# A change to a kernel

A Trainium2 kernel in raw Bass. Each change is traced through the code before it is run; then its result is given, and at the end why.

## The inputs

From the reference program:

~~~python
kernel_name = 'mk_xattn_ffn_d1_seqx_r8_c887e4'
~~~

The reference program's inputs, by name, type and shape:

~~~text
x: float32 [8, 256, 256]
ctx_2048: float32 [8, 1601, 256]
L0_xattn_context_lens: int32 [1]
L0_xattn_Wq: float32 [256, 256]
L0_xattn_bq: float32 [256]
L0_xattn_gq: float32 [256]
L0_xattn_Wk: float32 [256, 256]
L0_xattn_bk: float32 [256]
L0_xattn_gk: float32 [256]
L0_xattn_Wv: float32 [256, 256]
L0_xattn_bv: float32 [256]
L0_xattn_Wk_img: float32 [256, 256]
L0_xattn_bk_img: float32 [256]
L0_xattn_gk_img: float32 [256]
L0_xattn_Wv_img: float32 [256, 256]
L0_xattn_bv_img: float32 [256]
L0_xattn_Wo: float32 [256, 256]
L0_xattn_bo: float32 [256]
L0_ffn_gate_weight: float32 [64, 256]
L0_ffn_inv_mapping: int32 [8, 8]
L0_ffn_mask_up_W: float32 [8, 256, 8]
L0_ffn_gate_W: float32 [8, 176, 256]
L0_ffn_gate_qa: float32 [8, 8, 8, 256]
L0_ffn_gate_qb: float32 [8, 8, 176, 8]
L0_ffn_gate_scale: float32 [8, 176]
L0_ffn_up_W: float32 [8, 176, 256]
L0_ffn_up_qa: float32 [8, 8, 8, 256]
L0_ffn_up_qb: float32 [8, 8, 176, 8]
L0_ffn_up_scale: float32 [8, 176]
L0_ffn_down_W: float32 [8, 256, 176]
L0_ffn_down_qa: float32 [8, 8, 8, 176]
L0_ffn_down_qb: float32 [8, 8, 256, 8]
L0_ffn_down_scale: float32 [8, 256]
L0_ffn_sh_gate_W: float32 [352, 256]
L0_ffn_sh_up_W: float32 [352, 256]
L0_ffn_sh_down_W: float32 [256, 352]
~~~

## The kernel

This version passes the check below. Parts that the changes do not touch are left out, as marked.

~~~python
from contextlib import ExitStack
import numpy as np
import concourse.bass as bass
from concourse import mybir
F32 = mybir.dt.float32
BF16 = mybir.dt.bfloat16
I32 = mybir.dt.int32
ALU = mybir.AluOpType
ACT = mybir.ActivationFunctionType
AX = mybir.AxisListType.X
P = 128
B, SQ, D = 8, 256, 256
HEADS, HD = 16, 16
IMG, CTX = 257, 1601
TXT = CTX - IMG
NT_ALL = -(-CTX // P)
NT_SHORT = 4
SHORT_LEN = NT_SHORT * P - IMG
MIXED = IMG // P
S_ALL = NT_ALL + 1
QT = SQ // P
TOK = B * SQ
NTOK = TOK // P
SPLIT = 6 * HD
EXTRA = P - SPLIT
NEG = -float(2.0 ** 100)
FAR = float(2.0 ** 40)
GRP = 4
EXPERTS, SLOTS, RANK, TOPK = 8, 8, 8, 6
INTER, SHARED = 176, 352
I2 = INTER - P
E_ALL = EXPERTS * SLOTS
CH = 512
NCH = TOK // CH
CT = CH // P
EPS_LN, EPS_RMS = 1e-5, 1e-6
MAGIC = 0x5F3759DF
W1C = 4 * P
WR = E_ALL + EXPERTS
SH_T = [(0, P), (P, P), (2 * P, SHARED - 2 * P)]
class Chain:
    def __init__(self, eng, sem):
        self.eng, self.sem, self.n = eng, sem, 0
    def did(self, ins):
        ins.then_inc(self.sem, 1)
        self.n += 1
        return self.n
    def need(self, n):
        self.eng.wait_ge(self.sem, n)
    def link(self, ins):
        self.need(self.did(ins))
def clear(nc, sems):
    with nc.Block() as block:
        @block.gpsimd
        def _(pool):
            for s in sems:
                pool.sem_clear(s)
def rsqrt(dve, c, y, v, t):
    vi, yi = v.bitcast(I32), y.bitcast(I32)
    c.link(dve.tensor_scalar(yi, vi, 1, None, ALU.logical_shift_right))
    c.link(dve.tensor_scalar(yi, yi, -1.0, float(MAGIC), ALU.mult, ALU.add))
    for _ in range(4):
        c.link(dve.scalar_tensor_tensor(t, v, -0.5, y, ALU.mult, ALU.mult))
        c.link(dve.tensor_tensor(t, t, y, ALU.mult))
        c.link(dve.scalar_tensor_tensor(y, t, 1.5, y, ALU.add, ALU.mult))
def spread(ap, at, n):
    ap = ap.unsqueeze(at)
    shape = list(ap.shape)
    shape[at] = n
    return ap.broadcast_to(shape)
def attention(nc, g, NT, tag):
    S = NT + 1
    chunks = [list(range(c, min(c + 4, NT))) for c in range(0, NT, 4)]
    NC = len(chunks)
    kind = [0 if k < MIXED else 1 if k == MIXED else 2 for k in range(NT)]
    W = NT * P
    bank, x1 = g["bank"], g["x1"]
    with ExitStack() as ctx:
        def sb(n, s, d=F32):
            return ctx.enter_context(nc.sbuf_tensor(f"{n}_{tag}", s, d))
        sems = []
        def sem(n):
            sems.append(ctx.enter_context(nc.semaphore(f"{n}_{tag}")))
            return sems[-1]
        KT = sb("KT", [P, HEADS, W], BF16)
        QX = sb("QX", [P, HEADS, SQ], BF16)
        Vx = sb("Vx", [P, S, HEADS, 2 * HD])
        Kst = sb("Kst", [P, 4 * HEADS, SPLIT], BF16)
        Qst = sb("Qst", [P, QT * HEADS, SPLIT], BF16)
        M6 = sb("M6", [P, QT * HEADS, EXTRA], BF16)
        KV = sb("KV", [P, NT, 2 * D])
        ctxT = sb("ctxT", [P, S, 2, P])
        xb = sb("xb", [P, QT, D])
        xn = sb("xn", [P, QT, D])
        xnT = sb("xnT", [P, 2, SQ])
        q = sb("q", [P, QT, D])
        junk = sb("junk", [P, D])
        bn = sb("bn", [P, QT, 6])
        mv = sb("mv", [P, QT, 2])
        ms = sb("ms", [P, QT + NT])
        rs = sb("rs", [P, QT + NT])
        tmp = sb("tmp", [P, QT + NT])
        mx = sb("mx", [P, QT * HEADS, 2])
        mxt = sb("mxt", [P, QT * HEADS, NC])
        PT = sb("PT", [P, 2 if NT == NT_SHORT else 1, GRP, 4, SQ])
        PB = PT.shape[1]
        Osb = sb("Osb", [P, 2 * SQ])
        rden = sb("rden", [P, 4, GRP])
        att = sb("att", [P, QT, D])
        at1 = sb("at1", [P, QT, GRP, HD])
        at2 = sb("at2", [P, QT, GRP, HD])
        attT = sb("attT", [P, 2, SQ])
        kz = sb("kz", [P, NT])
        idf, idb = g["idf"], g["idb"]
        dvc, acc, plc = sem("dvc"), sem("acc"), sem("plc")
        loaded = sem("loaded")
        with ExitStack() as sctx:
            krow = sctx.enter_context(nc.sbuf_tensor(f"krow_{tag}", [P, W], F32))
            lenf = sctx.enter_context(nc.sbuf_tensor(f"lenf_{tag}", [P, 1], F32))
            flag = sctx.enter_context(nc.sbuf_tensor(f"flag_{tag}", [P, 1], F32))
            with nc.Block() as block:
                @block.sync
                def _(sp):
                    sp.dma_start(krow[SPLIT:P, :], g["key_rows"][:, 0:W]).then_inc(loaded, 16)
                @block.vector
                def _(dve):
                    c = Chain(dve, dvc)
                    c.did(dve.memset(QX[:], 0.0))
                    c.did(dve.memset(M6[:], 0.0))
                    c.did(dve.memset(Vx[:], 0.0))
                    c.link(dve.tensor_copy(lenf[:], g["len"][:]))
                    c.link(dve.tensor_scalar(flag[:], lenf[:], 1.0, None, ALU.is_ge))
                    c.did(dve.memset(M6[:, :, 0:1], 1.0))
                    c.did(dve.memset(QX[SPLIT:SPLIT + 1, :, :], 1.0))
                    for s in range(S):
                        c.did(dve.tensor_scalar(Vx[:, s, :, HD:2 * HD], Vx[:, s, :, HD:2 * HD],
                                                g["vmask"][:, s:s + 1], None, ALU.add))
                    c.did(dve.scalar_tensor_tensor(kz[:], g["is_txt"][:, 0:NT], flag[:, 0:1],
                                                   g["is_img"][:, 0:NT], ALU.mult, ALU.add))
                    dve.wait_ge(loaded, 16)
                    m = krow[SPLIT:SPLIT + 1, :]
                    c.link(dve.tensor_scalar(m, m, lenf[SPLIT:SPLIT + 1, 0:1], NEG, ALU.is_ge, ALU.mult))
                    c.link(dve.tensor_scalar(m, m, flag[SPLIT:SPLIT + 1, 0:1], None, ALU.mult))
                    c.link(dve.tensor_copy(KT[SPLIT:P, :, :], spread(krow[SPLIT:P, :], 1, HEADS)))
            clear(nc, sems)
        full = [sem("bank6_full"), sem("bank7_full")]
        free = [sem("bank6_free"), sem("bank7_free")]
        x_in, ctx_in = sem("x_in"), sem("ctx_in")
        xn_done = sem("xn_done")
        kn_done, qn_done = sem("kn_done"), sem("qn_done")
        v_done = sem("v_done")
        k1_done, k2_done, k3_done = sem("k1_done"), sem("k2_done"), sem("k3_done")
        r1_done, r2_done = sem("r1_done"), sem("r2_done")
        m_done = sem("m_done")
        m5_full, m5_free = sem("bank5_full"), sem("bank5_free")
        st_full, st_free = sem("st_full"), sem("st_free")
        p_used, o_copied = sem("p_used"), sem("o_copied")
        att_done = sem("att_done")
# ... lines 159 to 164 left out
        def take(eng, u):
            j = at[u]
            if j >= 2:
                eng.wait_ge(free[j % 2], j // 2)
            return bank(6 + j % 2)
        def see(eng, u):
            j = at[u]
            eng.wait_ge(full[j % 2], j // 2 + 1)
            return bank(6 + j % 2)
        def copied(eng, u):
            j = at[u]
            eng.wait_ge(free[j % 2], j // 2 + 1)
        def evac_engine(u):
            return "act" if u[0] in ("kt", "qt") and at[u] % 2 else "dve"
        n_chunk_k = lambda ci: len(chunks[ci])
        with nc.Fori(0, B) as b:
            with nc.Block() as block:
                @block.sync
                def _(sp):
                    sp.dma_start(xb[:], g["x"][bass.ds(b, 1)].rearrange("o (t p) d -> p (o t) d", p=P)).then_inc(x_in, 16)
                    sp.dma_start(ctxT[:], g["ctxT"][bass.ds(b, 1), :, 0:S * 2 * P]
                                 .rearrange("o p (s k n) -> p (o s) k n", s=S, k=2)).then_inc(ctx_in, 16)
                @block.gpsimd
                def _(pool):
                    c = Chain(pool, plc)
                    cp = lambda o, i: pool.tensor_scalar(o, i, 1.0, 0.0, ALU.mult, ALU.add)
                    for k in range(NT):
                        copied(pool, ("kv", k))
                        v = KV[:, k, D:2 * D].rearrange("p (h d) -> p h d", d=HD)
                        for s in ([k] if k < MIXED else [k, k + 1] if k == MIXED else [k + 1]):
                            pool.tensor_scalar(Vx[:, s, :, 0:HD], v, g["vmask"][:, s:s + 1], 0.0,
                                               ALU.mult, ALU.add).then_inc(v_done, 1)
                    for ci in range(-1, NC):
                        n = QT if ci < 0 else len(chunks[ci])
                        st = Qst if ci < 0 else Kst
                        src = (q[:] if ci < 0 else KV[:, chunks[ci][0]:chunks[ci][0] + n, 0:D])
                        rows = st[:, 0:n * HEADS, :].rearrange("p a (j d) -> p a j d", d=HD)
                        src = src.rearrange("p t (h d) -> p t h d", d=HD)
                        where2 = [1, 4] if ci < 0 else [3, 4]
                        where3 = [2] if ci < 0 else [5]
                        pool.wait_ge(r1_done, ci + 2)
                        for j in where2:
                            ins = cp(rows[:, :, j, :].rearrange("p (t h) d -> p t h d", h=HEADS), src)
                        ins.then_inc(k2_done, 1)
                        pool.wait_ge(r2_done, ci + 2)
                        for j in where3:
                            ins = cp(rows[:, :, j, :].rearrange("p (t h) d -> p t h d", h=HEADS), src)
                        ins.then_inc(k3_done, 1)
                @block.scalar
                def _(act):
                    copied(act, ("q",))
                    for i in range(QT):
                        act.activation(junk[:], q[:, i, :], ACT.Square, accum_out=ms[:, i:i + 1]).then_inc(acc, 1)
                        act.wait_ge(acc, i + 1)
                    for k in range(NT):
                        copied(act, ("kv", k))
                        act.activation(junk[:], KV[:, k, 0:D], ACT.Square,
                                       accum_out=ms[:, QT + k:QT + k + 1]).then_inc(acc, 1)
                        act.wait_ge(acc, QT + k + 1)
                    for ci in range(-1, NC):
                        n = QT if ci < 0 else len(chunks[ci])
                        st = Qst if ci < 0 else Kst
                        src = (q[:] if ci < 0 else KV[:, chunks[ci][0]:chunks[ci][0] + n, 0:D])
                        rows = st[:, 0:n * HEADS, :].rearrange("p a (j d) -> p a j d", d=HD)
                        src = src.rearrange("p t (h d) -> p t h d", d=HD)
                        act.wait_ge(qn_done if ci < 0 else kn_done, 1)
                        if ci > 0:
                            see(act, ("kt", ci - 1, HEADS // 2 - 1))
                        for j in ([0, 3, 5] if ci < 0 else [0, 1, 2]):
                            ins = act.activation(rows[:, :, j, :].rearrange("p (t h) d -> p t h d", h=HEADS), src, ACT.Copy)
                        ins.then_inc(k1_done, 1)
                        if ci >= 0:
                            for hp in range(HEADS // 2):
                                u = ("kt", ci, hp)
                                if evac_engine(u) == "act":
                                    src_b = see(act, u).bitcast(BF16)
                                    w = n * P
                                    act.activation(KT[0:SPLIT, 2 * hp:2 * hp + 2, ci * 4 * P:ci * 4 * P + w],
                                                   src_b[0:SPLIT, 0:2 * w].rearrange("p (h n) -> p h n", h=2),
                                                   ACT.Copy).then_inc(free[at[u] % 2], 1)
                    for hq in range(HEADS // 4):
                        u = ("qt", hq)
                        if evac_engine(u) == "act":
                            act.activation(QX[0:SPLIT, 4 * hq:4 * hq + 4, :],
                                           see(act, u).bitcast(BF16)[0:SPLIT, :].rearrange("p (h n) -> p h n", h=4),
                                           ACT.Copy).then_inc(free[at[u] % 2], 1)
                    n = 0
                    for gr in range(HEADS // GRP):
                        for ci in range(NC):
                            unit = gr * NC + ci
                            if unit >= PB:
                                act.wait_ge(p_used, unit - PB + 1)
                            for i in range(GRP):
                                act.wait_ge(st_full, n + 1)
                                w = len(chunks[ci]) * SQ
                                act.activation(PT[:, unit % PB, i, 0:len(chunks[ci]), :].rearrange("p k n -> p (k n)"),
                                               g["pair"](n % 2)[:, 0:w], ACT.Exp).then_inc(st_free, 1)
                                n += 1
                        act.wait_ge(p_used, (gr + 1) * NC)
                        if gr:
                            act.wait_ge(m5_full, 1 + gr)
                        act.activation(Osb[:], bank(4), ACT.Copy).then_inc(o_copied, 1)
# ... lines 267 to 282 left out
                    dve.tensor_copy(xnT[:].rearrange("p k n -> p (k n)"), see(dve, ("xn",))).then_inc(free[0], 1)
# ... lines 284 to 380 left out
                def _(pe):
# ... lines 382 to 443 left out
                    pe.wait_ge(m5_free, 1)
                    pe.wait_ge(v_done, S)
                    n = 0
                    for gr in range(HEADS // GRP):
                        if gr:
                            pe.wait_ge(o_copied, gr)
                        for ci in range(NC):
                            for i in range(GRP):
                                h = gr * GRP + i
                                if n >= 2:
                                    pe.wait_ge(st_free, n - 1)
                                for kk, k in enumerate(chunks[ci]):
                                    ins = pe.matmul(g["pair"](n % 2)[:, kk * SQ:(kk + 1) * SQ],
                                                    KT[:, h, k * P:(k + 1) * P], QX[:, h, :], start=True, stop=True)
                                ins.then_inc(st_full, 1)
                                n += 1
                            pe.wait_ge(st_free, n)
                            for kk, k in enumerate(chunks[ci]):
                                for s in ([k] if k < MIXED else [k, k + 1] if k == MIXED else [k + 1]):
                                    txt = s > MIXED
                                    first, last = s in (0, MIXED + 1), s in (MIXED, S - 1)
                                    for i in range(GRP):
                                        ins = pe.matmul(bank(4)[32 * i:32 * i + 32, SQ * txt:SQ * txt + SQ],
                                                        Vx[:, s, gr * GRP + i, :], PT[:, (gr * NC + ci) % PB, i, kk, :],
                                                        start=first, stop=last)
                            ins.then_inc(p_used, 1)
                        pe.wait_ge(o_copied, gr + 1)
                        pe.wait_ge(m5_free, gr + 1)
                        for i in range(4):
                            ins = pe.transpose(bank(5)[:, i * P:(i + 1) * P], Osb[:, i * P:(i + 1) * P], idf[:])
                        ins.then_inc(m5_full, 1)
                    pe.wait_ge(att_done, HEADS // GRP)
                    pe.wait_ge(m5_free, 5)
                    for k in range(2):
                        for i in range(QT):
                            ins = pe.transpose(bank(5)[:, k * SQ + i * P:k * SQ + (i + 1) * P],
                                               att[:, i, k * P:(k + 1) * P], idf[:])
                    ins.then_inc(m5_full, 1)
                    pe.wait_ge(m5_free, 6)
                    for i in range(QT):
                        for k in range(2):
                            ins = pe.matmul(bank(5)[:, i * D:(i + 1) * D], attT[:, k, i * P:(i + 1) * P], g["wo"][:, k, :],
                                            start=(k == 0), stop=(k == 1))
                    ins.then_inc(m5_full, 1)
            clear(nc, sems)
def routing(nc, g, ctx0):
    bank, x1, xT = g["bank"], g["x1"], g["xT"]
    with ExitStack() as ctx:
        def sb(n, s, d=F32):
            return ctx.enter_context(nc.sbuf_tensor(n, s, d))
        sems = []
        def sem(n):
            sems.append(ctx.enter_context(nc.semaphore(n)))
            return sems[-1]
        bn = sb("r_bn", [P, CT, 6])
        mv = sb("r_mv", [P, CT, 2])
        ms = sb("r_ms", [P, CT])
        rs = sb("r_rs", [P, CT])
        tmp = sb("r_tmp", [P, CT])
        xn = sb("r_xn", [P, CT, D])
        xTc = sb("r_xTc", [P, 2, CH])
        gw = sb("r_gw", [P, 2, E_ALL])
        pick = sb("r_pick", [E_ALL + 2, E_ALL])
        inv = sb("r_inv", [E_ALL + 2, E_ALL], I32)
        sc = sb("r_sc", [P, CT, E_ALL + 2])
        m1 = sb("r_m1", [P, CT, 1])
        s1 = sb("r_s1", [P, CT, 1])
        top = sb("r_top", [P, CT, 8])
        left = sb("r_left", [P, CT, E_ALL + 2])
        wdT = sb("r_wdT", [E_ALL + 2, CH])
        fl = sb("r_fl", [P, CT * EXPERTS, SLOTS])
        fm = sb("r_fm", [P, CT * EXPERTS, SLOTS])
        m8 = sb("r_m8", [P, CT * EXPERTS, 1])
        s8 = sb("r_s8", [P, CT * EXPERTS, 1])
        pk = sb("r_pk", [P, CT, WR])
        wTs = sb("r_wTs", [WR, CH])
        w_in, dvc = sem("r_w_in"), sem("r_dvc")
        with nc.Block() as block:
            @block.sync
            def _(sp):
                sp.dma_start(gw[:], g["gate_wT"]).then_inc(w_in, 16)
                sp.dma_start(inv[:], g["inv"].partition_broadcast(E_ALL + 2)).then_inc(w_in, 16)
            @block.vector
            def _(dve):
                c = Chain(dve, dvc)
                c.did(dve.memset(sc[:], 4.0))
                dve.wait_ge(w_in, 32)
                c.link(dve.tensor_copy(pick[:], inv[:]))
                c.link(dve.tensor_scalar(pick[:], pick[:], g["row"][0:E_ALL + 2, 0:1], None, ALU.is_equal))
        clear(nc, sems)
        full, dv, pe_s, ac = sem("r_full"), sem("r_dv"), sem("r_pe"), sem("r_ac")
        xn_d, xT_d, e_in, wd_d, wdT_d, pk_d, wT_d, out_d, ed = [sem(f"r_s{i}") for i in range(9)]
        with nc.Fori(0, NCH) as ch:
            with nc.Block() as block:
                @block.vector
                def _(dve):
                    c = Chain(dve, dvc)
                    xin = lambda i: x1[:, bass.ds(ch * CT + i, 1), :].rearrange("p o d -> p (o d)")
                    for i in range(CT):
                        c.did(dve.bn_stats(bn[:, i, :], xin(i)))
                    c.need(c.n)
                    for i in range(CT):
                        c.did(dve.bn_aggr(mv[:, i, :], bn[:, i, :]))
                    c.need(c.n)
                    c.link(dve.tensor_scalar(ms[:], mv[:, :, 1], EPS_LN, None, ALU.add))
                    rsqrt(dve, c, rs[:], ms[:], tmp[:])
                    for i in range(CT):
                        ins = dve.tensor_scalar(xn[:, i, :], xin(i), mv[:, i, 0:1], rs[:, i:i + 1],
                                                ALU.subtract, ALU.mult)
                    ins.then_inc(xn_d, 1)
                    for k in range(2):
                        dve.wait_ge(pe_s, k + 1)
                        dve.tensor_copy(xTc[:, k, :], bank(k)).then_inc(xT_d, 1)
                    dve.wait_ge(pe_s, 3)
                    lg = bank(2)[:, 0:CT * E_ALL].rearrange("p (t e) -> p t e", t=CT)
                    sc_ = sc[:, :, 0:E_ALL]
                    c.link(dve.tensor_reduce(m1[:], lg, AX, ALU.max))
                    dve.tensor_tensor(sc_, lg, m1[:].broadcast_to([P, CT, E_ALL]), ALU.subtract).then_inc(e_in, 1)
                    dve.wait_ge(ac, 1)
                    c.link(dve.tensor_reduce(s1[:], sc_, AX, ALU.add))
                    c.link(dve.reciprocal(s1[:], s1[:]))
                    c.link(dve.tensor_tensor(sc_, sc_, s1[:].broadcast_to([P, CT, E_ALL]), ALU.mult))
                    for i in range(CT):
                        c.did(dve.max(top[:, i, :], sc[:, i, :]))
                    c.need(c.n)
                    for i in range(CT):
                        c.did(dve.match_replace(left[:, i, :], top[:, i, :], sc[:, i, :], 0.0))
                    c.need(c.n)
                    dve.tensor_tensor(left[:], sc[:], left[:], ALU.subtract).then_inc(wd_d, 1)
                    dve.wait_ge(pe_s, 4)
                    dve.tensor_copy(wdT[:], bank(3)[0:E_ALL + 2, :]).then_inc(wdT_d, 1)
                    dve.wait_ge(pe_s, 5)
                    c.link(dve.tensor_copy(fl[:].rearrange("p a k -> p (a k)"), bank(4)[:, 0:CT * E_ALL]))
                    c.link(dve.tensor_scalar(fm[:], fl[:], 0.0, -1e9, ALU.is_equal, ALU.mult))
                    c.link(dve.tensor_tensor(fm[:], fm[:], fl[:], ALU.add))
                    c.link(dve.tensor_reduce(m8[:], fm[:], AX, ALU.max))
                    dve.tensor_tensor(fm[:], fm[:], m8[:].broadcast_to([P, CT * EXPERTS, SLOTS]),
                                      ALU.subtract).then_inc(e_in, 1)
                    c.link(dve.tensor_reduce(pk[:, :, E_ALL:WR].rearrange("p t e -> p t e"),
                                             fl[:].rearrange("p (t e) k -> p t e k", t=CT), AX, ALU.add))
                    dve.wait_ge(ac, 2)
                    c.link(dve.tensor_reduce(s8[:], fm[:], AX, ALU.add))
                    c.link(dve.reciprocal(s8[:], s8[:]))
                    dve.tensor_tensor(pk[:, :, 0:E_ALL].rearrange("p t (e k) -> p t e k", k=SLOTS),
                                      fm[:].rearrange("p (t e) k -> p t e k", t=CT),
                                      s8[:].rearrange("p (t e) o -> p t e o", t=CT).broadcast_to([P, CT, EXPERTS, SLOTS]),
                                      ALU.mult).then_inc(pk_d, 1)
                    dve.wait_ge(pe_s, 6)
                    dve.tensor_copy(wTs[:], bank(5)[0:WR, :]).then_inc(wT_d, 1)
                @block.scalar
                def _(act):
                    act.wait_ge(xT_d, 2)
                    act.activation(xT[:, :, bass.ds(ch * CH, CH)], xTc[:], ACT.Copy)
                    act.wait_ge(e_in, 1)
                    act.activation(sc[:, :, 0:E_ALL], sc[:, :, 0:E_ALL], ACT.Exp).then_inc(ac, 1)
                    act.wait_ge(e_in, 2)
                    act.activation(fm[:], fm[:], ACT.Exp).then_inc(ac, 1)
                @block.tensor
                def _(pe):
                    pe.wait_ge(xn_d, 1)
                    for k in range(2):
                        for i in range(CT):
                            ins = pe.transpose(bank(k)[:, i * P:(i + 1) * P], xn[:, i, k * P:(k + 1) * P], g["idf"][:])
                        ins.then_inc(pe_s, 1)
                    pe.wait_ge(xT_d, 2)
                    for i in range(CT):
                        for k in range(2):
                            ins = pe.matmul(bank(2)[:, i * E_ALL:(i + 1) * E_ALL], xTc[:, k, i * P:(i + 1) * P], gw[:, k, :],
                                            start=(k == 0), stop=(k == 1))
                    ins.then_inc(pe_s, 1)
                    pe.wait_ge(wd_d, 1)
                    for i in range(CT):
                        ins = pe.transpose(bank(3)[0:E_ALL + 2, i * P:(i + 1) * P], left[:, i, :], g["idf"][:])
                    ins.then_inc(pe_s, 1)
                    pe.wait_ge(wdT_d, 1)
                    for i in range(CT):
                        ins = pe.matmul(bank(4)[:, i * E_ALL:(i + 1) * E_ALL], wdT[:, i * P:(i + 1) * P], pick[:],
                                        start=True, stop=True)
                    ins.then_inc(pe_s, 1)
                    pe.wait_ge(pk_d, 1)
                    for i in range(CT):
                        ins = pe.transpose(bank(5)[0:WR, i * P:(i + 1) * P], pk[:, i, :], g["idf"][:])
                    ins.then_inc(pe_s, 1)
                @block.sync
                def _(sp):
                    sp.wait_ge(wT_d, 1)
                    sp.dma_start(g["wT_dram"][:, bass.ds(ch * CH, CH)], wTs[:]).then_inc(out_d, 16)
                    sp.wait_ge(out_d, 16)
            clear(nc, sems)
def experts(nc, g):
    bank, x1, xT = g["bank"], g["x1"], g["xT"]
    with ExitStack() as ctx:
        def sb(n, s, d=F32):
            return ctx.enter_context(nc.sbuf_tensor(n, s, d))
        sems = []
        def sem(n):
            sems.append(ctx.enter_context(nc.semaphore(n)))
            return sems[-1]
        W1 = sb("W1", [P, 2, W1C])
        MU = sb("MU", [P, 2, WR])
        WM = sb("WM", [WR, W1C])
        QB = sb("QB", [P, 3 * P])
        QS = sb("QS", [P, 3 * P])
        DW = sb("DW", [P, 2, D])
        DA = sb("DA", [P, 2, E_ALL])
        DB = sb("DB", [E_ALL, D])
        DS = sb("DS", [E_ALL, D])
        wT = sb("wT", [WR, TOK])
        WB = sb("WB", [P, TOK])
        SB = sb("SB", [P, TOK])
        aw = sb("aw", [P, CH])
        sg = sb("sg", [P, 2, CH])
        hh = sb("hh", [P, 2, CH])
        dw = sb("dw", [E_ALL, CH])
        w_in, wb_in, dvc, plc, wt_in = sem("w_in"), sem("wb_in"), sem("e_dvc"), sem("e_plc"), sem("wt_in")
        wm_full, wm_done, q_done = sem("wm_full"), sem("wm_done"), sem("qb_done")
        a_full, aw_done, g_full, sg_done, sgs_done, h_done = [sem(f"e_s{i}") for i in range(6)]
        d_full, dw_done, y_full, y_done = [sem(f"e_t{i}") for i in range(4)]
        SHW = sb("SHW", [P, 2, 2 * SHARED])
        SHD = sb("SHD", [P, 3, D])
        shh = sb("shh", [P, 3, CH])
        with nc.Block() as block:
            @block.sync
            def _(sp):
                sp.dma_start(SHW[:], g["sh_up_gateT"]).then_inc(w_in, 16)
                sp.dma_start(SHD[:], g["sh_downT"]).then_inc(w_in, 16)
                sp.dma_start(wT[:], g["wT_dram"]).then_inc(wt_in, 16)
                sp.wait_ge(wt_in, 16)
            @block.tensor
            def _(pe):
                pe.wait_ge(w_in, 32)
                for ch in range(NCH):
                    cols = slice(ch * CH, (ch + 1) * CH)
                    for i, (m, w) in enumerate(SH_T):
                        n = 3 * ch + i
                        if n:
                            pe.wait_ge(h_done, n)
                        for j in range(2):
                            for k in range(2):
                                ins = pe.matmul(bank(j)[0:w, :], SHW[:, k, j * SHARED + m:j * SHARED + m + w],
                                                xT[:, k, cols], start=(k == 0), stop=(k == 1))
                        ins.then_inc(g_full, 1)
                    pe.wait_ge(h_done, 3 * ch + 3)
                    if ch:
                        pe.wait_ge(y_done, ch)
                    for i in range(CT):
                        for j, (m, w) in enumerate(SH_T):
                            ins = pe.matmul(bank(2 + i // 2)[:, (i % 2) * D:(i % 2 + 1) * D], shh[0:w, j, i * P:(i + 1) * P],
                                            SHD[0:w, j, :], start=(j == 0), stop=(j == 2))
                    ins.then_inc(y_full, 1)
            @block.scalar
            def _(act):
                for n in range(3 * NCH):
                    w = SH_T[n % 3][1]
                    act.wait_ge(g_full, n + 1)
                    if n:
                        act.wait_ge(h_done, n)
                    act.activation(sg[0:w, 0, :], bank(0)[0:w, :], ACT.Silu).then_inc(sg_done, 1)
            @block.vector
            def _(dve):
                for ch in range(NCH):
                    for i, (m, w) in enumerate(SH_T):
                        n = 3 * ch + i
                        dve.wait_ge(sg_done, n + 1)
                        if ch and i == 0:
                            dve.wait_ge(y_full, ch)
                        dve.tensor_tensor(shh[0:w, i, :], bank(1)[0:w, :], sg[0:w, 0, :], ALU.mult).then_inc(h_done, 1)
                    dve.wait_ge(y_full, ch + 1)
                    xs = x1[:, ch * CT:(ch + 1) * CT, :].rearrange("p t d -> p (t d)")
                    dve.tensor_tensor(xs, xs, g["pair"](1), ALU.add).then_inc(y_done, 1)
        clear(nc, sems)
        with nc.Fori(0, EXPERTS) as f:
            with nc.Block() as block:
                @block.sync
                def _(sp):
                    one = bass.ds(f, 1)
                    for dst, name in ((W1[:], "w1T"), (MU[:], "muP")):
                        sp.dma_start(dst, g[name][one].rearrange("o p k n -> p (o k) n")).then_inc(w_in, 16)
                    sp.dma_start(QB[:], g["qbT"][one].rearrange("o p n -> p (o n)")).then_inc(w_in, 16)
                    sp.dma_start(QS[:], g["up_gate_scale"][one].rearrange("o n -> (o n)").partition_broadcast(P)).then_inc(w_in, 16)
                    for dst, name in ((DW[:], "downT"), (DA[:], "down_qaT")):
                        sp.dma_start(dst, g[name][one].rearrange("o p k n -> p (o k) n")).then_inc(w_in, 16)
                    sp.dma_start(DB[:], g["down_qbT"][one].rearrange("o p n -> p (o n)")).then_inc(w_in, 16)
                    sp.dma_start(DS[:], g["down_scale"][one].rearrange("o n -> (o n)").partition_broadcast(E_ALL)).then_inc(w_in, 16)
                    wk = g["wT_dram"][bass.ds(f * SLOTS, SLOTS), :]
                    for s in range(2):
                        sp.dma_start(WB[s * E_ALL:(s + 1) * E_ALL, :], spread(wk, 1, RANK)).then_inc(wb_in, 16)
                    sp.dma_start(SB[:], g["wT_dram"][bass.ds(f + E_ALL, 1), :].rearrange("o n -> (o n)").partition_broadcast(P)).then_inc(wb_in, 16)
                @block.gpsimd
                def _(pool):
                    pool.wait_ge(w_in, 128)
                    pool.tensor_tensor(QB[:], QB[:], QS[:], ALU.mult).then_inc(q_done, 1)
                    pool.tensor_tensor(DB[:], DB[:], DS[:], ALU.mult).then_inc(q_done, 1)
                    pool.wait_ge(wb_in, 48)
                    for n in range(NCH):
                        cols = slice(n * CH, (n + 1) * CH)
                        for j, w in ((0, P), (1, I2)):
                            pool.wait_ge(sg_done, 2 * n + j + 1)
                            if n + j:
                                pool.wait_ge(sgs_done, 2 * n + j)
                            pool.tensor_tensor(sg[64 * j:64 * j + w, j, :], sg[64 * j:64 * j + w, j, :],
                                               SB[64 * j:64 * j + w, cols], ALU.mult).then_inc(sgs_done, 1)
                @block.tensor
                def _(pe):
                    pe.wait_ge(w_in, 128)
                    for k in range(2):
                        ins = pe.matmul(bank(0)[0:WR, :], MU[:, k, :], W1[:, k, :], start=(k == 0), stop=(k == 1))
                    ins.then_inc(wm_full, 1)
                    pe.wait_ge(wm_done, 1)
                    pe.wait_ge(q_done, 2)
                    for n in range(NCH):
                        cols = slice(n * CH, (n + 1) * CH)
                        x_ = lambda k: xT[:, k, cols]
                        if n:
                            pe.wait_ge(aw_done, n)
                        o = bank(0)
                        for k in range(2):
                            pe.matmul(o, W1[:, k, 3 * P:4 * P], x_(k), start=(k == 0), stop=False)
                        pe.matmul(o, WM[:, 3 * P:4 * P], wT[:, cols], start=False, stop=True).then_inc(a_full, 1)
                        if n:
                            pe.wait_ge(h_done, 2 * n)
                        for i in range(3):
                            o = bank(1 + i)
                            for k in range(2):
                                pe.matmul(o, W1[:, k, i * P:(i + 1) * P], x_(k), start=(k == 0), stop=False)
                            pe.matmul(o, WM[:, i * P:(i + 1) * P], wT[:, cols], start=False, stop=False)
                        pe.wait_ge(aw_done, n + 1)
                        for i in range(3):
                            pe.matmul(bank(1 + i), QB[:, i * P:(i + 1) * P], aw[:], start=False, stop=True
                                      ).then_inc(g_full, 1)
                        pe.wait_ge(h_done, 2 * n + 2)
                        if n:
                            pe.wait_ge(dw_done, n)
                        for j, w in ((0, P), (1, I2)):
                            ins = pe.matmul(bank(4)[0:E_ALL, :], DA[0:w, j, :], hh[0:w, j, :], start=(j == 0), stop=(j == 1))
                        ins.then_inc(d_full, 1)
                        if n:
                            pe.wait_ge(y_done, n)
                        for i in range(CT):
                            o = bank(6 + i // 2)[:, (i % 2) * D:(i % 2 + 1) * D]
                            for j, w in ((0, P), (1, I2)):
                                pe.matmul(o, hh[0:w, j, i * P:(i + 1) * P], DW[0:w, j, :], start=(j == 0 and i % 2 == 0),
                                          stop=False, skip_group_check=True)
                        pe.wait_ge(dw_done, n + 1)
                        for i in range(CT):
                            ins = pe.matmul(bank(6 + i // 2)[:, (i % 2) * D:(i % 2 + 1) * D], dw[:, i * P:(i + 1) * P],
                                            DB[:], start=False, stop=True, skip_group_check=True)
                        ins.then_inc(y_full, 1)
                @block.scalar
                def _(act):
                    for n in range(NCH):
                        act.wait_ge(g_full, 3 * n + 3)
                        if n:
                            act.wait_ge(h_done, 2 * n)
                        act.activation(sg[:, 0, :], bank(1), ACT.Silu).then_inc(sg_done, 1)
                        act.activation(sg[64:64 + I2, 1, :], bank(3)[0:I2, :], ACT.Silu).then_inc(sg_done, 1)
                @block.vector
                def _(dve):
                    dve.wait_ge(wm_full, 1)
                    dve.tensor_copy(WM[:], bank(0)[0:WR, :]).then_inc(wm_done, 1)
                    dve.wait_ge(wb_in, 48)
                    for n in range(NCH):
                        cols = slice(n * CH, (n + 1) * CH)
                        dve.wait_ge(a_full, n + 1)
                        if n:
                            dve.wait_ge(g_full, 3 * n)
                        dve.tensor_tensor(aw[:], bank(0), WB[:, cols], ALU.mult).then_inc(aw_done, 1)
                        dve.wait_ge(sgs_done, 2 * n + 1)
                        if n:
                            dve.wait_ge(y_full, n)
                        dve.tensor_tensor(hh[:, 0, :], bank(2), sg[:, 0, :], ALU.mult).then_inc(h_done, 1)
                        dve.wait_ge(sgs_done, 2 * n + 2)
                        dve.tensor_tensor(hh[0:I2, 1, :], bank(3)[64:64 + I2, :], sg[64:64 + I2, 1, :], ALU.mult
                                          ).then_inc(h_done, 1)
                        dve.wait_ge(d_full, n + 1)
                        dve.tensor_tensor(dw[:], bank(4)[0:E_ALL, :], WB[0:E_ALL, cols], ALU.mult).then_inc(dw_done, 1)
                        dve.wait_ge(y_full, n + 1)
                        xs = x1[:, n * CT:(n + 1) * CT, :].rearrange("p t d -> p (t d)")
                        dve.tensor_tensor(xs, xs, g["pair"](3), ALU.add).then_inc(y_done, 1)
            clear(nc, sems)
def build(nc, a, out):
    g = dict(a)
    with ExitStack() as ctx:
        def sb(n, s, d=F32):
            return ctx.enter_context(nc.sbuf_tensor(n, s, d))
        psum = ctx.enter_context(nc.psum_tensor("psum", [P, 8, 512], F32))
        g["bank"] = lambda n: psum[:, n, :]
        g["pair"] = lambda n: psum[:, 2 * n:2 * n + 2, :].rearrange("p a n -> p (a n)")
        g["wT_dram"] = nc.dram_tensor("wT_dram", (WR, TOK), F32).ap()
        g["x1"] = sb("x1", [P, NTOK, D])
        idf, idb, row = sb("idf", [P, P]), sb("idb", [P, P], BF16), sb("row", [P, 1])
        g.update(idf=idf, idb=idb, row=row)
        loaded, cast, stored = [ctx.enter_context(nc.semaphore(n)) for n in ("c_loaded", "c_cast", "stored")]
        with ExitStack() as actx:
            ab = lambda n, s, d=F32: actx.enter_context(nc.sbuf_tensor(n, s, d))
            wq, wkv, wo = ab("wq", [P, 2, D]), ab("wkv", [P, 2, 2, 2 * D]), ab("wo", [P, 2, D])
            bq, gq, bo = ab("bq", [P, D]), ab("gq", [P, D]), ab("bo", [P, D])
            bkv, gk = ab("bkv", [P, 3, 2 * D]), ab("gk", [P, 3, D])
            vmask, is_img, is_txt = ab("vmask", [P, S_ALL]), ab("is_img", [P, NT_ALL]), ab("is_txt", [P, NT_ALL])
            ln = ab("ln", [P, 1], I32)
            pairs = [(idf[:], a["ident"]), (row[:], a["row_no"]), (wq[:], a["wqT"]), (wkv[:], a["wkvT"]), (wo[:], a["woT"]),
                     (bq[:], a["bq"].partition_broadcast(P)), (gq[:], a["gq"].partition_broadcast(P)),
                     (bo[:], a["bo"].partition_broadcast(P)), (vmask[:], a["vmask"]), (is_img[:], a["is_img"]),
                     (is_txt[:], a["is_txt"]), (ln[:], a["lens"].partition_broadcast(P))]
            for k, (lo, hi, which) in enumerate(((0, P, 0), (0, P, 1), (0, P, 1))):
                pairs.append((bkv[:, k, :], a["bkv"][which].partition_broadcast(P)))
                pairs.append((gk[:, k, :], a["gk"][which].partition_broadcast(P)))
            with nc.Block() as block:
                @block.sync
                def _(sp):
                    for dst, src in pairs:
                        sp.dma_start(dst, src).then_inc(loaded, 16)
                    sp.wait_ge(loaded, 16 * len(pairs))
                    sp.dma_start(bkv[0:1, 1, :], a["bkv"][0:1]).then_inc(stored, 16)
                    sp.dma_start(gk[0:1, 1, :], a["gk"][0:1]).then_inc(stored, 16)
                    sp.wait_ge(stored, 32)
                @block.vector
                def _(dve):
                    dve.wait_ge(loaded, 16 * len(pairs))
                    dve.tensor_copy(idb[:], idf[:]).then_inc(cast, 1)
            clear(nc, [loaded, cast, stored])
            g.update(wq=wq, wkv=wkv, wo=wo, bq=bq, gq=gq, bo=bo, bkv=bkv, gk=gk, vmask=vmask, is_img=is_img,
                     is_txt=is_txt, len=ln)
            if PATH == "both":
                n = nc.values_load(ln[0:1, 0:1], min_val=-(1 << 31), max_val=(1 << 31) - 1)
                raise NotImplementedError
            attention(nc, g, NT_SHORT if PATH == "short" else NT_ALL, PATH)
        with ExitStack() as ectx:
            g["xT"] = ectx.enter_context(nc.sbuf_tensor("xT", [P, 2, TOK], F32))
            routing(nc, g, ctx)
            experts(nc, g)
        with nc.Block() as block:
            @block.sync
            def _(sp):
                sp.dma_start(out.rearrange("b (t p) d -> p (b t) d", p=P), g["x1"][:]).then_inc(stored, 16)
                sp.wait_ge(stored, 16)
PATH = "short"
def lay_out(i):
    f = lambda n: np.ascontiguousarray(i[n])
    z = lambda *s: np.zeros(s, np.float32)
    halves = lambda w: np.ascontiguousarray(w.reshape(w.shape[:-2] + (w.shape[-2] // P, P, w.shape[-1])).swapaxes(-3, -2))
    o = {"x": f("x")}
    c = f("ctx_2048").transpose(0, 2, 1)
    slots = z(B, D, S_ALL, P)
    for k in range(NT_ALL):
        part = c[:, :, k * P:(k + 1) * P]
        if k == MIXED:
            slots[:, :, k, 0:1] = part[:, :, 0:1]
            slots[:, :, k + 1, 1:] = part[:, :, 1:]
        else:
            slots[:, :, k + (k > MIXED), 0:part.shape[2]] = part
    o["ctxT"] = np.ascontiguousarray(slots.reshape(B, 2, P, S_ALL, P).transpose(0, 2, 3, 1, 4)).reshape(B, P, -1)
    L = "L0_xattn_"
    o["wqT"], o["woT"] = halves(f(L + "Wq")), halves(f(L + "Wo"))
    wkv = np.stack([np.concatenate([f(L + "Wk_img"), f(L + "Wv_img")], 1), np.concatenate([f(L + "Wk"), f(L + "Wv")], 1)])
# ... lines 899 to 916 left out
    E = "L0_ffn_"
# ... lines 918 to 939 left out
    def pad(w, rows):
        p = z(w.shape[0], rows, w.shape[2])
        p[:, 0:w.shape[1]] = w
        return halves(p)
# ... lines 944 to 950 left out
def kernel(**inputs):
    import concourse.bacc as bacc
    from concourse.bass_utils import run_bass_kernel_spmd
    nc = bacc.Bacc("TRN2", target_bir_lowering=False, num_devices=1)
    arrays = {f"in_{k}": v for k, v in lay_out(inputs).items()}
    a = {k[3:]: nc.dram_tensor(k, v.shape, mybir.dt.from_np(v.dtype), kind="ExternalInput").ap() for k, v in arrays.items()}
    out = nc.dram_tensor("out", (B, SQ, D), F32, kind="ExternalOutput").ap()
    build(nc, a, out)
    return run_bass_kernel_spmd(nc, [arrays], core_ids=[0]).results[0]["out"]
~~~

## The check

Each version is built for the chip and then run in the instruction-level simulator with its race detector on. The run must end, and the outputs must be finite and agree with the reference within bounds. A version can fail by a data race, a semaphore race, a deadlock, NaN or inf, wrong values, a read of memory that it has not written, or a refusal by the build. The simulator fills memory that was never written with NaN and refuses most reads of bytes that still belong to an earlier tile. The race detector takes semaphore waits and drains, with what follows from them, as order. Queue order serves between TensorE's matmuls and transposes, except in the row-tile case below; on another engine it does not order a compute instruction's write after an earlier compute instruction's read, whatever the distance. It also counts as data races, when nothing orders them, two engines on one PSUM bank and 32-partition quadrant, reads included; two matmuls from different row tiles of one tiling mode into one bank and quadrant; and two Pool instructions in which different Q7 cores both read or both write the same 16 partitions, the cores being counted from each operand's start partition. A wait on an engine's compute instruction covers its earlier compute instructions. Most reads of SBUF or PSUM bytes last written under another tensor's name are refused, padding included.

## Change 1, to the kernel above

~~~diff
--- before.py
+++ after.py
@@ -38,6 +38,14 @@
 W1C = 4 * P
 WR = E_ALL + EXPERTS
 SH_T = [(0, P), (P, P), (2 * P, SHARED - 2 * P)]
+SEMAPHORES = (
+    "dvc", "acc", "plc", "loaded", "bank6_full", "bank7_full", "bank6_free", "bank7_free", "x_in", "ctx_in",
+    "xn_done", "kn_done", "qn_done", "v_done", "k1_done", "k2_done", "k3_done", "r1_done", "r2_done",
+    "m_done", "bank5_full", "bank5_free", "st_full", "st_free", "p_used", "o_copied", "att_done", "r_w_in",
+    "r_dvc", "r_pe", "r_ac", "r_xn", "r_xT", "r_exp_in", "r_wd", "r_wdT", "r_packed", "r_wT", "r_out", "w_in",
+    "wb_in", "e_dvc", "e_plc", "wt_in", "wm_full", "wm_done", "qb_done", "a_full", "aw_done", "g_full",
+    "sg_done", "sgs_done", "h_done", "d_full", "dw_done", "y_full", "y_done",
+)
 class Chain:
     def __init__(self, eng, sem):
         self.eng, self.sem, self.n = eng, sem, 0
@@ -80,7 +88,7 @@
             return ctx.enter_context(nc.sbuf_tensor(f"{n}_{tag}", s, d))
         sems = []
         def sem(n):
-            sems.append(ctx.enter_context(nc.semaphore(f"{n}_{tag}")))
+            sems.append(g["sems"][n])
             return sems[-1]
         KT = sb("KT", [P, HEADS, W], BF16)
         QX = sb("QX", [P, HEADS, SQ], BF16)
@@ -89,7 +97,6 @@
         Qst = sb("Qst", [P, QT * HEADS, SPLIT], BF16)
         M6 = sb("M6", [P, QT * HEADS, EXTRA], BF16)
         KV = sb("KV", [P, NT, 2 * D])
-        ctxT = sb("ctxT", [P, S, 2, P])
         xb = sb("xb", [P, QT, D])
         xn = sb("xn", [P, QT, D])
         xnT = sb("xnT", [P, 2, SQ])
@@ -104,24 +111,35 @@
         mxt = sb("mxt", [P, QT * HEADS, NC])
         PT = sb("PT", [P, 2 if NT == NT_SHORT else 1, GRP, 4, SQ])
         PB = PT.shape[1]
+        ctxT = (sb("ctxT", [P, S, 2, P]) if NT == NT_SHORT else
+                PT[:].rearrange("p a i k n -> p (a i k n)")[:, 0:S * 2 * P].rearrange("p (s k n) -> p s k n", s=S, k=2))
         Osb = sb("Osb", [P, 2 * SQ])
         rden = sb("rden", [P, 4, GRP])
-        att = sb("att", [P, QT, D])
+        att = sb("att", [P, QT, D]) if NT == NT_SHORT else xn
         at1 = sb("at1", [P, QT, GRP, HD])
         at2 = sb("at2", [P, QT, GRP, HD])
-        attT = sb("attT", [P, 2, SQ])
+        attT = sb("attT", [P, 2, SQ]) if NT == NT_SHORT else xnT
         kz = sb("kz", [P, NT])
         idf, idb = g["idf"], g["idb"]
         dvc, acc, plc = sem("dvc"), sem("acc"), sem("plc")
         loaded = sem("loaded")
         with ExitStack() as sctx:
-            krow = sctx.enter_context(nc.sbuf_tensor(f"krow_{tag}", [P, W], F32))
+            krow = KV[:].rearrange("p k n -> p (k n)")[:, 0:W]
             lenf = sctx.enter_context(nc.sbuf_tensor(f"lenf_{tag}", [P, 1], F32))
             flag = sctx.enter_context(nc.sbuf_tensor(f"flag_{tag}", [P, 1], F32))
             with nc.Block() as block:
                 @block.sync
                 def _(sp):
                     sp.dma_start(krow[SPLIT:P, :], g["key_rows"][:, 0:W]).then_inc(loaded, 16)
+                @block.scalar
+                def _(act):
+                    act.wait_ge(loaded, 16)
+                @block.tensor
+                def _(pe):
+                    pe.wait_ge(loaded, 16)
+                @block.gpsimd
+                def _(pool):
+                    pool.wait_ge(loaded, 16)
                 @block.vector
                 def _(dve):
                     c = Chain(dve, dvc)
@@ -182,7 +200,7 @@
                 @block.sync
                 def _(sp):
                     sp.dma_start(xb[:], g["x"][bass.ds(b, 1)].rearrange("o (t p) d -> p (o t) d", p=P)).then_inc(x_in, 16)
-                    sp.dma_start(ctxT[:], g["ctxT"][bass.ds(b, 1), :, 0:S * 2 * P]
+                    sp.dma_start(ctxT[:, :, :, :], g["ctxT"][bass.ds(b, 1), :, 0:S * 2 * P]
                                  .rearrange("o p (s k n) -> p (o s) k n", s=S, k=2)).then_inc(ctx_in, 16)
                 @block.gpsimd
                 def _(pool):
@@ -493,7 +511,7 @@
             return ctx.enter_context(nc.sbuf_tensor(n, s, d))
         sems = []
         def sem(n):
-            sems.append(ctx.enter_context(nc.semaphore(n)))
+            sems.append(g["sems"][n])
             return sems[-1]
         bn = sb("r_bn", [P, CT, 6])
         mv = sb("r_mv", [P, CT, 2])
@@ -531,8 +549,9 @@
                 c.link(dve.tensor_copy(pick[:], inv[:]))
                 c.link(dve.tensor_scalar(pick[:], pick[:], g["row"][0:E_ALL + 2, 0:1], None, ALU.is_equal))
         clear(nc, sems)
-        full, dv, pe_s, ac = sem("r_full"), sem("r_dv"), sem("r_pe"), sem("r_ac")
-        xn_d, xT_d, e_in, wd_d, wdT_d, pk_d, wT_d, out_d, ed = [sem(f"r_s{i}") for i in range(9)]
+        pe_s, ac = sem("r_pe"), sem("r_ac")
+        xn_d, xT_d, e_in, wd_d = sem("r_xn"), sem("r_xT"), sem("r_exp_in"), sem("r_wd")
+        wdT_d, pk_d, wT_d, out_d = sem("r_wdT"), sem("r_packed"), sem("r_wT"), sem("r_out")
         with nc.Fori(0, NCH) as ch:
             with nc.Block() as block:
                 @block.vector
@@ -637,7 +656,7 @@
             return ctx.enter_context(nc.sbuf_tensor(n, s, d))
         sems = []
         def sem(n):
-            sems.append(ctx.enter_context(nc.semaphore(n)))
+            sems.append(g["sems"][n])
             return sems[-1]
         W1 = sb("W1", [P, 2, W1C])
         MU = sb("MU", [P, 2, WR])
@@ -657,8 +676,9 @@
         dw = sb("dw", [E_ALL, CH])
         w_in, wb_in, dvc, plc, wt_in = sem("w_in"), sem("wb_in"), sem("e_dvc"), sem("e_plc"), sem("wt_in")
         wm_full, wm_done, q_done = sem("wm_full"), sem("wm_done"), sem("qb_done")
-        a_full, aw_done, g_full, sg_done, sgs_done, h_done = [sem(f"e_s{i}") for i in range(6)]
-        d_full, dw_done, y_full, y_done = [sem(f"e_t{i}") for i in range(4)]
+        a_full, aw_done, g_full = sem("a_full"), sem("aw_done"), sem("g_full")
+        sg_done, sgs_done, h_done = sem("sg_done"), sem("sgs_done"), sem("h_done")
+        d_full, dw_done, y_full, y_done = sem("d_full"), sem("dw_done"), sem("y_full"), sem("y_done")
         SHW = sb("SHW", [P, 2, 2 * SHARED])
         SHD = sb("SHD", [P, 3, D])
         shh = sb("shh", [P, 3, CH])
@@ -830,6 +850,7 @@
         g["bank"] = lambda n: psum[:, n, :]
         g["pair"] = lambda n: psum[:, 2 * n:2 * n + 2, :].rearrange("p a n -> p (a n)")
         g["wT_dram"] = nc.dram_tensor("wT_dram", (WR, TOK), F32).ap()
+        g["sems"] = {n: ctx.enter_context(nc.semaphore(n)) for n in SEMAPHORES}
         g["x1"] = sb("x1", [P, NTOK, D])
         idf, idb, row = sb("idf", [P, P]), sb("idb", [P, P], BF16), sb("row", [P, 1])
         g.update(idf=idf, idb=idb, row=row)
@@ -840,7 +861,8 @@
             bq, gq, bo = ab("bq", [P, D]), ab("gq", [P, D]), ab("bo", [P, D])
             bkv, gk = ab("bkv", [P, 3, 2 * D]), ab("gk", [P, 3, D])
             vmask, is_img, is_txt = ab("vmask", [P, S_ALL]), ab("is_img", [P, NT_ALL]), ab("is_txt", [P, NT_ALL])
-            ln = ab("ln", [P, 1], I32)
+            ln, isfew = ab("ln", [P, 1], I32), ab("isfew", [P, 1], I32)
+            lf, lg = ab("lf", [P, 1]), ab("lg", [P, 1])
             pairs = [(idf[:], a["ident"]), (row[:], a["row_no"]), (wq[:], a["wqT"]), (wkv[:], a["wkvT"]), (wo[:], a["woT"]),
                      (bq[:], a["bq"].partition_broadcast(P)), (gq[:], a["gq"].partition_broadcast(P)),
                      (bo[:], a["bo"].partition_broadcast(P)), (vmask[:], a["vmask"]), (is_img[:], a["is_img"]),
@@ -860,14 +882,20 @@
                 @block.vector
                 def _(dve):
                     dve.wait_ge(loaded, 16 * len(pairs))
-                    dve.tensor_copy(idb[:], idf[:]).then_inc(cast, 1)
+                    c = Chain(dve, cast)
+                    c.did(dve.tensor_copy(idb[:], idf[:]))
+                    c.link(dve.tensor_copy(lf[:], ln[:]))
+                    c.link(dve.tensor_scalar(lg[:], lf[:], 1.0, None, ALU.is_ge))
+                    c.link(dve.tensor_scalar(lf[:], lf[:], float(SHORT_LEN), None, ALU.is_le))
+                    c.link(dve.tensor_tensor(isfew[:], lf[:], lg[:], ALU.mult))
             clear(nc, [loaded, cast, stored])
             g.update(wq=wq, wkv=wkv, wo=wo, bq=bq, gq=gq, bo=bo, bkv=bkv, gk=gk, vmask=vmask, is_img=is_img,
                      is_txt=is_txt, len=ln)
-            if PATH == "both":
-                n = nc.values_load(ln[0:1, 0:1], min_val=-(1 << 31), max_val=(1 << 31) - 1)
-                raise NotImplementedError
-            attention(nc, g, NT_SHORT if PATH == "short" else NT_ALL, PATH)
+            few = nc.values_load(isfew[0:1, 0:1], min_val=0, max_val=1)
+            with nc.If(few > 0):
+                attention(nc, g, NT_SHORT, "few")
+            with nc.Else():
+                attention(nc, g, NT_ALL, "all")
         with ExitStack() as ectx:
             g["xT"] = ectx.enter_context(nc.sbuf_tensor("xT", [P, 2, TOK], F32))
             routing(nc, g, ctx)
@@ -877,7 +905,6 @@
             def _(sp):
                 sp.dma_start(out.rearrange("b (t p) d -> p (b t) d", p=P), g["x1"][:]).then_inc(stored, 16)
                 sp.wait_ge(stored, 16)
-PATH = "short"
 def lay_out(i):
     f = lambda n: np.ascontiguousarray(i[n])
     z = lambda *s: np.zeros(s, np.float32)
~~~

### Trace

1. Hunks in order.
 - `SEMAPHORES`: a tuple of names.
 - `attention.sem`: takes `g["sems"][n]` instead of allocating.
 - `ctxT`: its own buffer if NT is 4, else a view of `PT`.
 - `att`, `attT`: own buffers if NT is 4, else `xn`, `xnT`.
 - `krow`: a view of `KV`.
 - Setup block: `act`, `pe` and `pool` each wait `loaded` 16.
 - The context DMA: target written `ctxT[:, :, :, :]`.
 - `routing`, `experts`: semaphores by name; `full`, `dv`, `ed` go.
 - `build`: `g["sems"]`; new `isfew`, `lf`, `lg`; a five-step chain on `cast`; `values_load`, `nc.If`, `nc.Else` around two `attention` calls; `PATH` goes.

2. Semaphore names. Is any requested name missing from the tuple? Attention asks for `dvc`, `acc`, `plc`, `loaded`, the four bank6/7 names, `x_in` through `att_done`, with `bank5_full` and `bank5_free`; all are listed. Routing asks for `r_w_in`, `r_dvc`, `r_pe`, `r_ac`, `r_xn`, `r_xT`, `r_exp_in`, `r_wd`, `r_wdT`, `r_packed`, `r_wT`, `r_out`; all are listed. Experts asks for `w_in` through `y_done`; all are listed. The count is 57, plus `c_loaded`, `c_cast`, `stored`: 60, against the 256 on the core that the Trainium skill gives in its Quick Reference, of which some are reserved. `loaded` and `c_loaded` are separate names.

3. Counts across uses. Attention's `sems` list still holds every semaphore it took, and `clear(nc, sems)` runs after setup and at the end of each Fori trip. On trip 0 `dvc` starts at 0 because setup's clear has run; on trips 3 and 7 the end-of-trip clear has. Routing and experts share no name with attention, so no leftover value can meet another wait. The removed `full`, `dv`, `ed` have no wait or increment in the printed routing body.

4. Extra waits on `loaded`. SP's DMA adds 16 in total and four engines wait for 16. No wait subtracts, so each is met. Pool clears it in the following block, after its own wait and after the others have left the setup block. The clear therefore follows both the increments and the waits.

5. `krow` in `KV`, short path. NT is 4, W is 512, and `KV` has 4*512 = 2048 columns per partition, so `[:, 0:W]` is inside it. The DMA writes partitions 96..127 and DVE waits `loaded` before touching `m`, which is partition 96. Two linked in-place operations and a linked copy into `KT[SPLIT:P]` follow. The last link waits until the copy is done. Could a later `KV` write race with that read? The first `KV` write is in the Fori block, after DVE has waited on the copy and after the clear block. The name on those bytes is `KV` throughout; partitions 0..95 of that region are not read as `krow`. `krow` is now an access pattern, and `krow[SPLIT:P, :]` followed by `spread` needs only slicing and broadcasting. The partition start of 96 is unchanged.

6. The other views. For the short path `ctxT`, `att` and `attT` remain buffers of their own and `PB` is 2; `ctxT[:, :, :, :]` names the same elements as `ctxT[:]`. For the long path S is 14, so `ctxT` needs 14*256 = 3584 floats and `PT` has 1*4*4*256 = 4096: within bounds. The partition remains dim 0. Whether long-path reads of `xn` and `PT` finish before their reuse rests partly on left-out lines; it matters only if that branch runs.

7. Space of the long branch, per partition.
 - Outside: `x1` 16384, `idf` 512, `idb` 256, `row` 4; constants 2048+8192+2048+3072+6144+3072 = 24576; masks 160; four one-word tensors 16. Sum 41908.
 - Attention: `KT` 53248, `QX` 8192, `Vx` 28672, `Kst` 12288, `Qst` 6144, `M6` 2048, `KV` 26624, `xb`/`xn`/`xnT`/`q` 8192, `junk` 1024, `bn`+`mv` 64, `ms`/`rs`/`tmp` 180, `mx`+`mxt` 768, `PT` 16384, `Osb` 2048, `rden` 64, `at1`+`at2` 1024, `kz` 52, `lenf`+`flag` 8. Sum 167024.
 - Total 208932, against about 208 KiB: about 3,900 bytes are left. Rounding small tensors to 32 bytes would add roughly 300, so it fits. The short branch's tensors leave with their ExitStack before the second call, so the two sums do not add.

8. The flag chain. Does any link read before its producer is done? `c.did(idb copy)` makes `cast` 1. `lf` is copied from `ln`, link waits 2. `lg = lf >= 1`, link waits 3. `lf = lf <= 255` in place, link waits 4. `isfew = lf*lg`, link waits 5. The in-place write comes after the wait covering `lg`'s read of `lf`. `ln` was loaded under `16 * len(pairs)`. All operands are SBUF fp32 or int32, legal for VectorE. Values are exactly 0.0 or 1.0, so the int32 result is 0 or 1, matching `min_val=0, max_val=1`.

9. The load and branch. `values_load` reads `isfew[0:1, 0:1]` after the constants block, where DVE waited for 5, and after the clear block. `isfew` sits in `actx`, alive through both branches; its bytes can be reused only later, after many blocks. Which branch runs? The passing version hard-wired NT 4, whose result suits only 1 <= length <= 255 when text beyond 512 keys is to be ignored, so `few` is expected to be 1. The layout of `lens` is in left-out lines. All engines see the same value, so no engine should enter a different branch. The Trainium skill does not say how `nc.Else` is spelled or lowered; that is the residual build risk.

10. After the join. Routing and experts use the same buffers and waits as before, under renamed semaphores. For instance `sem("r_exp_in")` still reaches 1 and 2 for ACT, and `sem("sgs_done")` still counts 2*n+1 and 2*n+2 for DVE. PSUM use is unchanged; no bank pairing moves.

11. Weighing. No printed line yields a race, an unmet wait, or an overflow. The riskiest new access is `krow` inside `KV`; it closes with `c.link(dve.tensor_copy(KT[SPLIT:P, :, :], ...))`, which finishes before any `KV` write. The tightest point is the long branch's space, with about 4 KB spare. Next in risk are the builder's handling of the If/Else pair and the unrun long path. The forecast is a pass through the short branch.

Verdict before the run: it passes the check (chance of passing: 76 in 100).

### Result

The version passed the check.

## Why change 1 passed

A near version was refused by the build:

~~~text
AssertionError: ran out of SBUF while allocating tensor attT_all (dt.float32[128, 2, 256]); need 2048B, have 1696B (base=227648, top=229344)
  line 965, in kernel: build(nc, a, out)
  line 878, in build: attention(nc, g, NT_ALL, "all")
  line 113, in attention: attT = sb("attT", [P, 2, SQ])
  line 80, in sb: return ctx.enter_context(nc.sbuf_tensor(f"{n}_{tag}", s, d))
~~~

From that version to this one (the hunks that bear on the fault; 8 others are left out):

~~~diff
--- before.py
+++ after.py
@@ -108,8 +116,8 @@
         Osb = sb("Osb", [P, 2 * SQ])
         rden = sb("rden", [P, 4, GRP])
-        att = sb("att", [P, QT, D])
+        att = sb("att", [P, QT, D]) if NT == NT_SHORT else xn
         at1 = sb("at1", [P, QT, GRP, HD])
         at2 = sb("at2", [P, QT, GRP, HD])
-        attT = sb("attT", [P, 2, SQ])
+        attT = sb("attT", [P, 2, SQ]) if NT == NT_SHORT else xnT
         kz = sb("kz", [P, NT])
         idf, idb = g["idf"], g["idb"]
@@ -117,5 +125,5 @@
         loaded = sem("loaded")
         with ExitStack() as sctx:
-            krow = sctx.enter_context(nc.sbuf_tensor(f"krow_{tag}", [P, W], F32))
+            krow = KV[:].rearrange("p k n -> p (k n)")[:, 0:W]
             lenf = sctx.enter_context(nc.sbuf_tensor(f"lenf_{tag}", [P, 1], F32))
             flag = sctx.enter_context(nc.sbuf_tensor(f"flag_{tag}", [P, 1], F32))
~~~

The tightest place is SBUF in `attention(nc, g, NT_ALL, "all")`, which must fit at build time whichever branch a run takes.

The near version stopped at `attT = sb("attT", [P, 2, SQ])`: 2048 bytes needed, 1696 left (229344 - 227648). It had already given `att` 2048 bytes of its own. In this version `att = ... else xn` and `attT = ... else xnT` take no new bytes on the long path, so the base after `at2` falls to 225600.

`krow` needed the same treatment. Its own buffer would take 1664 * 4 = 6656 bytes, more than the 3744 then left. `krow = KV[:]...[:, 0:W]` removes it. With `kz`, `lenf` and `flag` at 64, 32 and 32 bytes (likely 32-byte rounding), 3616 bytes remain.

The rule is the allocator's limit, from the message. The SBUF page's 16 KiB scratch fits the figures: the near version's tensors up to `at2` sum to 210920, and 227648 - 210920 = 16728, that is 16384 plus 344, of which rounding each tensor up to 32 bytes would account for 216.

Sharing `KV` is safe in the printed code: `c.link(dve.tensor_copy(KT[SPLIT:P, :, :], ...))` ends the last `krow` read before the Fori block. The `xn` and `xnT` reuse rests partly on left-out lines. No output shown proves that the long branch ran.

On a chip. No chip run of this version is shown, and a pass in the simulator leaves that open.

The trace in hindsight. The forecast was right. Step 7 decided it: 41908 + 167024 = 208932, leaving about 3,900 of about 212,800 before padding. From the message's base and top, 3616 are left, so the fit holds. No step that bears on the result is found false; step 8 slips in saying that all operands are fp32 or int32, since `idb`, the target of the chain's first copy, is bf16, which VectorE also writes in SBUF. Step 2's 57 names and step 8's five increments recount correctly.

The result settles that the builder accepts the `nc.If`/`nc.Else` pair and that both branches are allocated one after the other. Step 6 left the `xn` and `PT` reuse partly to left-out lines. Step 9 guessed that `few` is 1 and that no engine takes another branch. A passing run does not show which branch was taken, so the long path's values and ordering remain not run as far as the evidence shows.

To carry over. When a second run-time branch (`nc.If`/`nc.Else`) with larger tensors is added, add up that branch's SBUF in bytes, padding and scratch included, even if the test's inputs take the other branch. For each buffer then shared to make it fit, find the wait that ends the old use.
